# A change to a kernel

A Trainium2 kernel in raw Bass for eight cores. Each change is traced through the code before it is run; then its result is given, and at the end why.

## The inputs

From the reference program:

~~~python
kernel_name = 'mk_seq_postln_d1_jaxref_1024_76fb9e'
def setup_inputs(seed: int = 0):
    np.random.seed(seed)
    _w = jnp.asarray
    def _L0_attn_setup():
        import jax, jax.numpy as jnp
        import numpy as np
        N_HEADS = 16
        ROPE_BASE = 10000.0
        def _rope_tables(seq_len, d_head, dtype):
            inv_freq = 1.0 / ROPE_BASE ** (jnp.arange(0, d_head, 2, dtype=jnp.float32) / d_head)
            t = jnp.arange(seq_len, dtype=jnp.float32)
            freqs = t[:, None] * inv_freq[None, :]
            return (jnp.cos(freqs).astype(dtype), jnp.sin(freqs).astype(dtype))
        def _apply_rope(x, cos, sin):
            half = x.shape[-1] // 2
            x1, x2 = (x[..., :half], x[..., half:])
            return jnp.concatenate([x1 * cos - x2 * sin, x2 * cos + x1 * sin], axis=-1)
        key = jax.random.key(seed)
        k1, k2, k3 = jax.random.split(key, 3)
        d_model = 1024
        x = jax.random.normal(k1, (2, 2048, d_model), dtype=jnp.float32)
        w_qkv = jax.random.normal(k2, (d_model, 3 * d_model), dtype=jnp.float32) * d_model ** (-0.5)
        w_out = jax.random.normal(k3, (d_model, d_model), dtype=jnp.float32) * d_model ** (-0.5)
        return {'x': x, 'w_qkv': w_qkv, 'w_out': w_out}
    _L0_attn_in = _L0_attn_setup()
    def _L0_ffn_setup():
        import jax, jax.numpy as jnp
        import numpy as np
        HIDDEN = 1024
        INNER = 4096
        def _weight_quant(w):
            scale = 1.0 / jnp.clip(jnp.mean(jnp.abs(w)), 1e-05)
            wq = jnp.clip(jnp.round(w * scale), -1.0, 1.0) / scale
            return w + jax.lax.stop_gradient(wq - w)
        def _act_quant(x):
            scale = 127.0 / jnp.clip(jnp.max(jnp.abs(x), axis=-1, keepdims=True), 1e-05)
            xq = jnp.clip(jnp.round(x * scale), -128.0, 127.0) / scale
            return x + jax.lax.stop_gradient(xq - x)
        def _bitlinear(x, w):
            return jnp.einsum('bsi,oi->bso', _act_quant(x), _weight_quant(w))
        key = jax.random.key(seed)
        k0, k1, k2, k3 = jax.random.split(key, 4)
        x = jax.random.normal(k0, (4, 2048, HIDDEN), dtype=jnp.float32)
        w_gate = jax.random.normal(k1, (INNER, HIDDEN), dtype=jnp.float32) / np.sqrt(HIDDEN)
        w_up = jax.random.normal(k2, (INNER, HIDDEN), dtype=jnp.float32) / np.sqrt(HIDDEN)
        w_down = jax.random.normal(k3, (HIDDEN, INNER), dtype=jnp.float32) / np.sqrt(INNER)
        return {'x': x, 'w_gate': w_gate, 'w_up': w_up, 'w_down': w_down}
    _L0_ffn_in = _L0_ffn_setup()
    _d = {
        "L0_attn_x": _L0_attn_in["x"],
        "L0_attn_w_qkv": _L0_attn_in["w_qkv"],
        "L0_attn_w_out": _L0_attn_in["w_out"],
        "L0_ffn_w_gate": _L0_ffn_in["w_gate"],
        "L0_ffn_w_up": _L0_ffn_in["w_up"],
        "L0_ffn_w_down": _L0_ffn_in["w_down"],
    }
    _x0 = _d["L0_attn_x"]
    _d["L0_attn_x"] = jax.random.normal(jax.random.fold_in(jax.random.key(seed), 1), (8, 2048, 1024), dtype=_x0.dtype)
    del _x0
    return _d
~~~

## The kernel

This version passes the check below. Parts that the changes do not touch are left out, as marked.

~~~python
import contextlib
import numpy as np
import ml_dtypes
import concourse.bass as bass
import concourse.mybir as mybir
from concourse.bass_utils import run_bass_kernel_spmd
F32 = mybir.dt.float32
F16 = mybir.dt.float16
BF16 = mybir.dt.bfloat16
FP8 = mybir.dt.float8e4
AF = mybir.ActivationFunctionType
ALU = mybir.AluOpType
AXX = mybir.AxisListType.X
S = 2048
D = 1024
H = 16
DH = 64
NP = 8
INNER = 4096
NT = 16
NW = INNER * D
CSTAB = 25.0
UN = 2048
INV2PI = float(np.float32(1.0 / (2.0 * np.pi)))
TPI_HI = float(np.float32(2.0 * np.pi))
TPI_LO = float(np.float32(2.0 * np.pi - np.float64(np.float32(2.0 * np.pi))))
PI_CL = float(np.nextafter(np.float32(np.pi), np.float32(0.0)))
# ... lines 28 to 30 left out
CONST_VALS = [0.0, -CSTAB, 1e-5, RND16, -RND16]
NCST = 16
SB0 = 16512
SBEND = 229368
class Lane:
    def __init__(self, sem, embed):
        self.sem = sem
        self.embed = embed
        self.n = 0
        self.q = []
        self.seen = {}
    def need(self, after):
        want = []
        for tok in after:
            if tok is None:
                continue
            sem, val = tok
            if self.seen.get(sem.name, 0) >= val:
                continue
            self.seen[sem.name] = val
            want = [w for w in want if w[0].name != sem.name] + [tok]
        return want
    def do(self, fn, *after):
        self.n += 1
        self.q.append((fn, self.need(after), self.sem, 1))
        return (self.sem, self.n)
    def quiet(self, fn, *after):
        self.q.append((fn, self.need(after), None, 0))
    def dma(self, slot, out, in_, *after):
        slot.n += 16
        self.q.append((lambda e: e.dma_start(out=out, in_=in_),
                       self.need(after), slot.sem, 16))
        return (slot.sem, slot.n)
    def turn(self, slot, out, in_, *after):
        slot.n += 16
        self.q.append((lambda e: e.dma_start_transpose(out=out, in_=in_),
                       self.need(after), slot.sem, 16))
        return (slot.sem, slot.n)
# ... lines 69 to 81 left out
class Slot:
    def __init__(self, sem):
        self.sem = sem
        self.n = 0
    def tok(self):
        return (self.sem, self.n)
def build_program():
    nc = bass.Bass("TRN2", target_bir_lowering=False)
    d_x = nc.dram_tensor("x", [S, D], F32, kind="ExternalInput").ap()
    d_xu = nc.dram_tensor("xu", [8, 128, UN], F32, kind="ExternalInput").ap()
    d_wqk = nc.dram_tensor("wqk", [8, 128, UN], F32, kind="ExternalInput").ap()
    d_wv = nc.dram_tensor("wv", [4, 128, UN], F32, kind="ExternalInput").ap()
    d_wo = nc.dram_tensor("wo", [4, 128, UN], F32, kind="ExternalInput").ap()
    d_wg = nc.dram_tensor("wg", [16, 128, UN], F32, kind="ExternalInput").ap()
    d_wu = nc.dram_tensor("wu", [16, 128, UN], F32, kind="ExternalInput").ap()
    d_wd = nc.dram_tensor("wd", [16, 128, UN], F32, kind="ExternalInput").ap()
    d_cst = nc.dram_tensor("cst", [128, NCST], F32, kind="ExternalInput").ap()
    d_pos = nc.dram_tensor("pos", [128, 512], F32, kind="ExternalInput").ap()
    d_ones = nc.dram_tensor("ones", [128, 128], F32, kind="ExternalInput").ap()
    d_out = nc.dram_tensor("out", [S, D], F32, kind="ExternalOutput").ap()
    d_tern = [nc.dram_tensor(f"tern{m}", [128, 16 * UN], FP8, kind="Internal").ap()
              for m in range(2)]
    d_aor = nc.dram_tensor("aor", [NP, 128, S], BF16, kind="Internal").ap()
    d_hq = nc.dram_tensor("hqs", [NT, 128, INNER], F16, kind="Internal").ap()
    d_y1 = nc.dram_tensor("y1s", [NT, 128, D], F32, kind="Internal").ap()
    d_tab = nc.dram_tensor("tab", [3, 32, S], BF16, kind="Internal").ap()
    es = contextlib.ExitStack()
    with es:
        def sem(name):
            return es.enter_context(nc.semaphore(name))
        pe = Lane(sem("pe"), False)
        act = Lane(sem("act"), True)
        dve = Lane(sem("dve"), True)
        pool = Lane(sem("pool"), True)
        sp = Lane(sem("sp"), False)
        def slots(name, n):
            return [Slot(sem(f"{name}{i}")) for i in range(n)]
        place = {"n": 0}
        def at(name, off, shape, dt):
            place["n"] += 1
            size = int(np.prod(shape[1:])) * mybir.dt.size(dt)
            assert SB0 + off + size <= SBEND, (off, shape)
            t = nc.alloc_sbuf_tensor_at(f"{name}_{place['n']}", [shape[0], int(np.prod(shape[1:]))],
                                        dt, offset=SB0 + off)
            v = t[:]
            if len(shape) == 3:
                v = v.rearrange("p (a b) -> p a b", a=shape[1])
            if len(shape) == 4:
                v = v.rearrange("p (a b c) -> p a b c", a=shape[1], b=shape[2])
            return v
        K = 1024
# ... lines 133 to 141 left out
        O = 2208
# ... lines 143 to 154 left out
        V = at("V", o_V, [128, NT, H * DH], BF16)
        QK = [[at("QK", o_QK + (2 * b + w) * 4 * K, [128, S], BF16) for w in range(2)] for b in range(3)]
        cosT = at("cosT", o_cs, [128, S], BF16)
        sinT = at("sinT", o_cs + 4 * K, [128, S], BF16)
        E = [at("E", o_E + i * 2 * K, [128, 2, 512], BF16) for i in range(5)]
# ... lines 160 to 167 left out
        NR = 7
# ... lines 169 to 171 left out
        TG = at("TG", o_xT, [128, 8, 4096], FP8)
        TD = at("TD", o_V, [128, 32, 1024], FP8)
        TU = at("TU", o_ring, [128, 8, 4096], FP8)
        wo = at("wo", o_wqk, [128, 8, 1024], BF16)
        h = at("h", o_QK, [128, 8, 512], F32)
        y2 = [at("y2", o_QK + 16 * K, [128, 1024], F32)]
# ... lines 178 to 191 left out
        def banks(name, n=1):
            return es.enter_context(nc.psum_tensor(name, [128, n * 512], F32))[:]
        SC = [banks(f"sc_{i}", 2) for i in range(2)]
        AV = [banks(f"av_{i}") for i in range(2)]
        SU = banks("su")
        PJ = banks("pj")
        G = [SC[0][:, i * 512:(i + 1) * 512] for i in range(2)]
        U = [SC[1][:, i * 512:(i + 1) * 512] for i in range(2)]
        DN = AV
        OP = PJ
        def c_(i):
            return cst[:, i:i + 1]
# ... lines 204 to 212 left out
        def load(src, i):
            t = sp.dma(s_ring[i], ring[i], src, free[i])
            pend.append((i, t))
        def take():
            return pend.pop(0)
# ... lines 218 to 221 left out
        NK = 4
# ... lines 223 to 242 left out
        def kept(u):
            return u[0] == "B" and u[2] >= 16 - NK
        def src_of(u):
            if u[0] == "qk":
                return d_wqk[u[1]]
            return wsrc[u[1]][u[2]]
# ... lines 249 to 251 left out
        def top_up(i):
            if nload["n"] < len(allsrc):
                load(allsrc[nload["n"]], i)
                nload["n"] += 1
        for i in range(NR):
            top_up(i)
        f_hi, f_lo = c_(0), c_(1)
        a1 = dve.do(lambda e: e.tensor_scalar(tb[1], tb[0], f_hi, 0.0, ALU.mult, ALU.add), t_cst, t_pos)
        a2 = dve.do(lambda e: e.scalar_tensor_tensor(tb[2], tb[0], f_lo, tb[1], ALU.mult, ALU.add), a1)
        a3 = dve.do(lambda e: e.tensor_scalar(tb[3], tb[2], INV2PI, RND32, ALU.mult, ALU.add), a2)
        a4 = dve.do(lambda e: e.tensor_scalar(tb[4], tb[3], -RND32, 0.0, ALU.add, ALU.add), a3)
        a5 = dve.do(lambda e: e.scalar_tensor_tensor(tb[5], tb[4], -TPI_HI, tb[2], ALU.mult, ALU.add), a4)
        a6 = dve.do(lambda e: e.scalar_tensor_tensor(tb[6], tb[4], -TPI_LO, tb[5], ALU.mult, ALU.add), a5)
        a7 = dve.do(lambda e: e.tensor_scalar(tb[7], tb[6], PI_CL, -PI_CL, ALU.min, ALU.max), a6)
        b1 = act.do(lambda e: e.activation(tbb[0], tb[7], AF.Sin), a7)
        b2 = act.do(lambda e: e.activation(tbb[1], tb[7], AF.Sin, scale=-1.0), a7)
        b3 = act.do(lambda e: e.activation(tb[1], tb[7], AF.Sin, scale=0.5), a7)
        a8 = dve.do(lambda e: e.tensor_tensor(tb[3], tb[1], tb[1], ALU.mult), b3)
        a9 = dve.do(lambda e: e.tensor_scalar(tbb[2], tb[3], -2.0, 1.0, ALU.mult, ALU.add), a8)
        s_t = slots("tb", 2)
        for k, tk in ((1, b2), (0, b1), (2, a9)):
            for q in range(4):
                pool.dma(s_t[0], d_tab[k][:, q * 512:(q + 1) * 512],
                         tbb[k][q * 32:(q + 1) * 32, :], tk)
        tt = s_t[0].tok()
        for b in range(4):
            pool.dma(s_t[1], cosT[b * 32:(b + 1) * 32, :], d_tab[2], tt)
            pool.dma(s_t[1], sinT[b * 32:(b + 1) * 32, :], d_tab[0 if b % 2 else 1], tt)
        t_tab = s_t[1].tok()
        t_tabw = s_t[0].tok()
        t_onb = pool.do(lambda e: e.memset(onesb, 1.0))
        alt = {"n": 0}
        def cast(dst, i, tk, *after):
            srcap = ring[i]
            if len(dst.shape) == 3:
                srcap = srcap.rearrange("p (a b) -> p a b", a=dst.shape[1])
            alt["n"] += 1
            if alt["n"] > 7 or (alt["n"] > 2 and alt["n"] % 2 == 1):
                t = dve.do(lambda e: e.tensor_copy(dst, srcap), tk, *after)
            else:
                t = act.do(lambda e: e.activation(dst, srcap, AF.Copy), tk, *after)
            free[i] = t
            top_up(i)
            return t
        wqk_free = [None, None]
        t_wqk = {}
        t_x = {}
        t_wv = []
        nx = 0
        nv = 0
        for kd in kinds:
            i, tk = take()
            if kd == "qk":
                t_wqk[0] = cast(wqk[0], i, tk)
            elif kd == "x":
                nb, hf = nx // 2, nx % 2
                nx += 1
                t_x[(nb, hf)] = cast(xT[:, hf * 4:hf * 4 + 4, nb * 512:(nb + 1) * 512], i, tk)
            else:
                n, hf = nv // 2, nv % 2
                t_wv.append(cast(wv[:, hf * 4:hf * 4 + 4, n * 512:(n + 1) * 512], i, tk))
                nv += 1
        pj_free = {"pj": None, "su": None}
        s_sw = slots("sw", 2)
        swp_free = [None] * 2
        qk_free = [None] * 3
        t_rope = {}
        fill = []
        def proj_group(c, w, nb, bk="pj"):
            B = PJ if bk == "pj" else SU
            out = []
            for kc in range(8):
                def one(kc=kc):
                    toks = []
                    if kc == 0:
                        while c not in t_wqk:
                            bg_item()
                        toks = [t_wqk[c], t_x[(nb, 0)], t_x[(nb, 1)], pj_free[bk]]
                    cuts = ((0, 128),) if c == 0 else ((0, 64), (64, 128))
                    for a, z in cuts:
                        fn = lambda e, a=a, z=z: e.matmul(
                            B[a:z, :], wqk[c % 2][:, kc, w * 128 + a:w * 128 + z],
                            xT[:, kc, nb * 512:(nb + 1) * 512], start=(kc == 0), stop=(kc == 7))
                        if kc == 7 and z == 128:
                            t = pe.do(fn)
                        else:
                            pe.quiet(fn, *toks)
                    if kc < 7:
                        return
                    dst = QK[c % 3][w][:, nb * 512:(nb + 1) * 512]
                    t2 = act.do(lambda e: e.activation(dst, B, AF.Copy), t, qk_free[c % 3])
                    pj_free[bk] = t2
                    if w == 0 and nb == 3:
                        wqk_free[c % 2] = t
                    if nb == 3:
                        rope(c, w, t2)
                out.append(one)
            return out
        def rope(c, w, t2):
            X, W = QK[c % 3][w], swp[w]
            def swap(bs):
                for b in bs:
                    o = b ^ 1
                    pool.dma(s_sw[w], W[b * 32:(b + 1) * 32, :], X[o * 32:(o + 1) * 32, :], t2, swp_free[w])
                if bs[0]:
                    later(11 if c else 5, lambda: finish(s_sw[w].tok()))
            def finish(ts):
                r1 = dve.do(lambda e: e.tensor_tensor(W, W, sinT, ALU.mult), ts, t_tab)
                r2 = dve.do(lambda e: e.tensor_tensor(X, X, cosT, ALU.mult))
                r3 = dve.do(lambda e: e.tensor_tensor(X, X, W, ALU.add), r1, r2)
                swp_free[w] = r3
                t_rope[(c, w)] = r3
            later(1 if c == 0 else 2, lambda: swap((0, 1)))
            later(1 if c == 0 else 3, lambda: swap((2, 3)))
        clock = {"n": 0}
        todo = []
        def later(n, fn):
            todo.append((clock["n"] + n, fn))
        def tick():
            clock["n"] += 1
            due = [f for d, f in todo if d <= clock["n"]]
            todo[:] = [(d, f) for d, f in todo if d > clock["n"]]
            for f in due:
                f()
        def flush():
            while todo:
                tick()
        def pair_proj(c):
            out = []
            for w in (1, 0):
                for nb in range(4):
                    out += proj_group(c, w, nb)
            return out
        t_part = [None] * 3
        thr_due = []
        def run_thr():
            while thr_due:
                m = thr_due.pop(0)
                if t_thr[m] is None:
                    thresholds(m)
        hold = {}
        t_wo = []
        t_thr = [None] * 3
        f8n = {"n": 0}
        s_f8 = slots("f8", 4)
        f8tok = [None] * 4
        cmp_free = [None, None]
        t_tern = [[], [], []]
        t_wvdone = {}
        def bg_item():
            u = seq.pop(0)
            i, tk = hold.pop((u[1], u[2])) if kept(u) else take()
            if u[0] == "qk":
                c = u[1]
                t_wqk[c] = dve.do(lambda e: e.tensor_copy(wqk[c % 2],
                                  ring[i].rearrange("p (a b) -> p a b", a=8)), tk, wqk_free[c % 2])
                free[i] = t_wqk[c]
                later(2, lambda: top_up(i))
                return
            kind, m, n = u
            if kind == "A":
                t = dve.do(lambda e: e.tensor_reduce(part[:, m, n:n + 1], ring[i], AXX, ALU.add,
                                                     apply_absolute_value=True), tk)
                t_part[m] = t
                if n >= 16 - NK and m < 2:
                    hold[(m, n)] = (i, t)
                else:
                    free[i] = t
                    later(2, lambda: top_up(i))
                if n == 15:
                    later(3, lambda: thr_due.append(m))
                return
            while t_thr[m] is None:
                if len(fill) % 8 == 0:
                    if m not in thr_due:
                        thr_due.append(m)
                    run_thr()
                else:
                    fill.pop(0)()
            k = f8n["n"] % 2
            k4 = f8n["n"] % 4
            f8n["n"] += 1
            rs = wsc[:, m * 4:m * 4 + 1]
            t1 = dve.do(lambda e: e.tensor_scalar(cmp_[k], ring[i], rs, F8_STEP, ALU.mult, ALU.min, saturate=False),
                        tk, t_thr[m], cmp_free[k], t_wvdone["t"])
            t2 = dve.do(lambda e: e.tensor_scalar(f8o[k4], cmp_[k], -F8_STEP, 1.0 / F8_STEP,
                                                  ALU.max, ALU.mult, saturate=False),
                        t1, f8tok[k4])
            cmp_free[k] = t2
            free[i] = t2
            slot = s_f8[k4]
            f8tok[k4] = (slot.sem, slot.n + 16)
            t_tern[m].append(f8tok[k4])
            def store():
                sp.dma(slot, d_tern[m][:, n * UN:(n + 1) * UN], f8o[k4], t2)
                top_up(i)
            later(2, store)
        def thresholds(m):
            a = dve.do(lambda e: e.tensor_reduce(tiny[:, m:m + 1], part[:, m, :], AXX, ALU.add), t_part[m])
            t = pe.do(lambda e: e.matmul(PJ[:, 0:1], ones, tiny[:, m:m + 1], start=True, stop=True),
                      a, t_one, pj_free["pj"])
            me = wsc[:, m * 4 + 2:m * 4 + 3]
            t1 = dve.do(lambda e: e.tensor_scalar(me, PJ[:, 0:1], 1.0 / NW, 1e-5, ALU.mult, ALU.max), t)
            pj_free["pj"] = t1
            t2 = dve.do(lambda e: e.reciprocal(tiny[:, 8 + m:9 + m], me), t1)
            t_thr[m] = dve.do(lambda e: e.tensor_scalar(wsc[:, m * 4:m * 4 + 1], tiny[:, 8 + m:9 + m], F8_STEP, None,
                                                        ALU.mult), t2)
        VB = [SC[i // 2][:, (i % 2) * 512:(i % 2 + 1) * 512] for i in range(4)]
        vb_free = [None] * 4
# ... lines 461 to 463 left out
        for nb in range(4):
# ... lines 465 to 468 left out
            for hf in range(2):
                for tq in range(4 * nb, 4 * nb + 4):
                    b = vn % 4
                    vn += 1
                    for kc in range(8):
# ... lines 474 to 481 left out
                        else:
                            t = pe.do(fn)
                    dst = V[:, tq, hf * 512:(hf + 1) * 512]
                    sv = VB[b]
                    vb_free[b] = act.do(lambda e, dst=dst, sv=sv: e.activation(dst, sv, AF.Copy), t)
                    t_V[(tq, hf)] = vb_free[b]
                    if nb >= 1:
# ... lines 489 to 494 left out
        SC = [t.rearrange("p (a b) -> p a b", a=2) for t in SC]
        LAG = 3
        NE = 5
        steps = [(c, j, kc) for c in range(NP) for j in range(4) for kc in range(4 * j + 3)]
        def parts_of(s):
            c, j, kc = steps[s]
            if kc == 4 * j + 2:
                return [(kc, 256, 0), (kc + 1, 384, 256)]
            lo = max(0, kc - 4 * j) * 128
            return [(kc, lo, lo)]
# ... lines 505 to 510 left out
        r_free = [None, None]
        s_ao = slots("ao", 2)
        ao_last = [None, None]
        ao_tok = {}
        nfill = 0.0
        for c in range(1, NP):
            fill += pair_proj(c)
        bgdone = 0.0
        bgrate = len(seq) / float(nstep - 52)
        blk = {"n": 0}
        t_lastsc = None
        def scores(s):
            c, j, kc = steps[s]
            Q, Kt = QK[c % 3]
            out = SC[s % 2]
            toks = [t_rope[(c, 0)], t_rope[(c, 1)], t_exp.get(s - 2)]
            if s < 2:
                toks += [vb_free[2 * s], vb_free[2 * s + 1]]
            ps = parts_of(s)
            for k, lo, at_ in ps:
                for hh in range(2):
                    p0 = hh * 64
                    fn = lambda e, p0=p0, hh=hh, k=k, lo=lo, at_=at_: e.matmul(
                        out[:, hh, at_:at_ + 512 - lo], Kt[p0:p0 + 64, k * 128:(k + 1) * 128],
                        Q[p0:p0 + 64, j * 512 + lo:(j + 1) * 512], start=True, stop=True)
                    if hh == 1 and k == ps[-1][0]:
                        t = pe.do(fn)
                    else:
                        pe.quiet(fn, *toks)
                        toks = []
            Et = E[s % NE]
            more = [t_av.get(s - NE)]
            if s < NE:
                more += [t_tabw]
            a, z = ps[0][2], ps[-1][2] + 512 - ps[-1][1]
            t2 = act.do(lambda e: e.activation(Et[:, :, a:z], out[:, :, a:z], AF.Exp,
                                               bias=c_(4), scale=0.125), t, *more)
            t_exp[s] = t2
            if len(ps) == 2:
                tri = Et.rearrange("p a (b q) -> p a b q", q=256)[:, :, :, 0:128]
                t2 = pool.do(lambda e: e.affine_select(tri, tri, [[0, 2], [0, 2], [1, 128]], ALU.is_ge, 0.0,
                                                       base=0, channel_multiplier=-1), t2)
            elif kc >= 4 * j:
                tri = Et[:, :, a:a + 128]
                t2 = pool.do(lambda e: e.affine_select(tri, tri, [[0, 2], [1, 128]], ALU.is_ge, 0.0,
                                                       base=0, channel_multiplier=-1), t2)
            t_E[s] = t2
            return t
        def attend(s):
            c, j, kc = steps[s]
            n = 4 * c + j
            sp_ = kc == 4 * j + 2
            todo_ = [(0, s)] if kc == 0 else [(0, s), (1, s - 1), (1, s)] if kc == 1 else [(0, s), (1, s)]
            for what, q in todo_:
                ps = parts_of(q)
                for k, lo, at_ in ps:
                    for hh in range(2):
                        dst = (AV[n % 2], SU)[what][hh * 64:(hh + 1) * 64, lo:512]
                        w = (V[:, k, (2 * c + hh) * 64:(2 * c + hh + 1) * 64], onesb)[what]
                        end = sp_ and q == s and k == ps[-1][0]
                        fn = lambda e, hh=hh, w=w, dst=dst, q=q, k=k, lo=lo, at_=at_, end=end: e.matmul(
                            dst, w, E[q % NE][:, hh, at_:at_ + 512 - lo], start=k == 0, stop=end)
                        toks = []
                        if what == 0 and hh == 0:
                            toks = [t_E[s], t_V[(k, c // 4)], t_onb]
                            if k == 0:
                                toks += [av_free[n % 2]]
                        if what == 1 and hh == 0 and k == 0:
                            toks = [su_free]
                        if what == 1 and hh == 1 and k == ps[-1][0]:
                            t_av[q] = pe.do(fn)
                        else:
                            pe.quiet(fn, *toks)
            if sp_:
                finish_block(c, j, n, t_av[s])
        def finish_block(c, j, n, t):
            nonlocal su_free
            p = n % 2
            more = [t_tabw] if n < 2 else []
            e1 = act.do(lambda e: e.activation(Lb[p], SU, AF.Ln), t, *more)
            su_free = e1
            e2 = act.do(lambda e: e.activation(Rb[p], Lb[p], AF.Exp, scale=-1.0), e1, r_free[p])
            def norm():
                o = ao[p]
                n2 = dve.do(lambda e: e.tensor_tensor(o, AV[p], Rb[p], ALU.mult), e2, ao_last[p], *more)
                r_free[p] = n2
                av_free[p] = n2
                def store():
                    ao_tok[(c, j)] = ao_last[p] = sp.dma(s_ao[p], d_aor[c][:, j * 512:(j + 1) * 512], o, n2)
                later(2, store)
            later(4 if c < NP - 1 else 2, norm)
        s_w = slots("w2", 8)
        t_w = [[None] * 4, [None] * 4]
        def load_w(m, dst, cells, q, *after):
            n = cells // 4
            t_w[m][q] = sp.dma(s_w[4 * m + q], dst[:, n * q:n * (q + 1), :],
                                 d_tern[m][:, q * 8192:(q + 1) * 8192].rearrange(
                                     "p (a b) -> p a b", a=n), *after, *t_tern[m])
        s_in = slots("in", 4)
        s_out = slots("ot", 2)
        aot_free = [None, None]
        xt_free = [None, None]
        t_in = {}
        def load_tile(t):
            p = t % 2
            a = sp.dma(s_in[p], aot[p], d_aor.rearrange("c p s -> p c s")[:, :, t * 128:(t + 1) * 128],
                      aot_free[p], *[ao_tok[(c, t // 4)] for c in range(NP)])
            b = sp.dma(s_in[2 + p], xt[p], d_x[t * 128:(t + 1) * 128, :], xt_free[p])
            t_in[t] = (a, b)
        op_free = None
        s_xr = Slot(sem("xr"))
        s_hr = slots("hr", 4)
        xraw_free = [None]
        hraw_free = [None] * 4
        t_xraw = {}
        t_hraw = {}
        g_free = [None, None]
        u_free = [None, None]
        dn_free = [None, None]
        sg_free = [None, None]
        h_free = [None] * 8
        hq_free = [None] * 8
        xq_free = None
        xqT_free = [None, None]
        y1_free = [[], []]
        yr_free = [None, None]
        s_y1 = slots("y1", 2)
        s_yr = slots("yr", 2)
        s_hs = slots("hs", 4)
        t_y1s = {}
        t_yr = {}
        t_hs_ = {}
        LAGD = 4
        gmean, umean, dmean = wsc[:, 2:3], wsc[:, 6:7], wsc[:, 10:11]
        def col(t, i):
            k = (t % 5) * 36 + i
            return st[:, k:k + 1]
        def cols(t, i, n):
            k = (t % 5) * 36 + i
            return st[:, k:k + n]
        tk1 = {}
        t_y1 = {}
        t_xq = {}
        t_xqT = {}
        t_hq = {}
        t_hqT = {}
        t_h2 = {}
        t_hqs = {}
        bank_free = {}
        def cols2(t, i, n):
            k = (t % 2) * 20 + i
            return st2[:, k:k + n]
        t_stat = {}
        t_dn = {}
        t_hs = {}
        def outproj(t, hf, cs=range(8)):
            nonlocal op_free
            p = t % 2
            y = y1[p]
            for c in cs:
                fn = lambda e, c=c: e.matmul(OP, aot[p][:, c, :], wo[:, c, hf * 512:(hf + 1) * 512],
                                             start=(c == 0), stop=(c == 7))
                if c == 0:
                    pe.quiet(fn, t_in[t][0], *t_wo, op_free)
                elif c < 7:
                    pe.quiet(fn)
                else:
                    tm = pe.do(fn)
            if cs[-1] < 7:
                return
            a = dve.do(lambda e: e.tensor_tensor(y[:, hf * 512:(hf + 1) * 512], OP,
                                                 xt[p][:, hf * 512:(hf + 1) * 512], ALU.add),
                       tm, t_in[t][1], *y1_free[p])
            op_free = a
            b = dve.do(lambda e: e.bn_stats(cols(t, 6 * hf, 6), y[:, hf * 512:(hf + 1) * 512]), a)
            if hf == 1:
                aot_free[p] = tm
                xt_free[p] = a
                if t + 2 < NT:
                    load_tile(t + 2)
                tk1[t] = dve.do(lambda e: e.bn_aggr(cols(t, 12, 2), cols(t, 0, 12)), b)
        def norm1(t, mode):
            y = y1[t % 2]
            def rstd():
                if mode == "early":
                    a = act.do(lambda e: e.activation(col(t, 14), col(t, 13), AF.Ln, bias=c_(5)), tk1[t])
                    return act.do(lambda e: e.activation(col(t, 15), col(t, 14), AF.Exp, scale=-0.5), a)
                a = act.do(lambda e: e.activation(col(t, 14), col(t, 13), AF.Sqrt, bias=c_(5)), tk1[t])
                return dve.do(lambda e: e.reciprocal(col(t, 15), col(t, 14)), a)
            def scale(b):
                c = dve.do(lambda e: e.tensor_scalar(y, y, col(t, 12), col(t, 15), ALU.subtract, ALU.mult), b)
                t_y1s[t] = sp.dma(s_y1[t % 2], d_y1[t], y, c)
                d = dve.do(lambda e: e.tensor_reduce(col(t, 16), y, AXX, ALU.max, apply_absolute_value=True), c)
                f = dve.do(lambda e: e.tensor_scalar(col(t, 17), col(t, 16), 1e-5, 1.0 / 127.0,
                                                     ALU.max, ALU.mult), d)
                g = dve.do(lambda e: e.reciprocal(col(t, 18), col(t, 17)), f)
                dve.do(lambda e: e.tensor_tensor(col(t, 19), col(t, 17), gmean, ALU.mult))
                t_hs[t] = dve.do(lambda e: e.tensor_tensor(col(t, 20), col(t, 17), umean, ALU.mult))
                return g
            def quant(g):
                t_xq[t] = act.do(lambda e: e.activation(xq[0], y, AF.Identity, bias=c_(6), scale=col(t, 18)),
                                 g, xq_free)
                y1_free[t % 2] = [t_y1s[t], t_xq[t]]
                xturn(t)
            if mode == "early":
                later(1, lambda: done.append(scale(rstd())))
                later(5, lambda: quant(done.pop(0)))
            elif mode == "apart":
                done.append(rstd())
# ... lines 720 to 725 left out
        def xturn(t):
            nonlocal xq_free
            xq_free = t_xraw[t] = sp.turn(s_xr, xraw, xq[0], t_xq[t], xraw_free[0])
        def xtrans(t):
            o = xqT[t % 2].rearrange("p a b -> p (a b)")
            t_xqT[t] = dve.do(lambda e: e.tensor_scalar(o, xraw.rearrange("p a b -> p (a b)"), -RND16, None, ALU.add),
                              t_xraw[t], xqT_free[t % 2])
            xraw_free[0] = t_xqT[t]
        def gateup(t, n):
            b = n % 2
            x_ = xqT[t % 2]
            for dst, W, wt in ((G[b], TG, t_w[0][n // 2]), (U[b], TU, t_w[1][n // 2])):
                fr = g_free[b] if dst is G[b] else u_free[b]
                for kc in range(8):
                    fn = lambda e, kc=kc, dst=dst, W=W: e.matmul(
                        dst, x_[:, kc, :], W[:, n, kc * 512:(kc + 1) * 512],
                        start=(kc == 0), stop=(kc == 7))
                    if kc == 0:
# ... lines 744 to 748 left out
                if W is TG:
                    a = act.do(lambda e: e.activation(sg[b], G[b], AF.Silu, scale=col(t, 19)),
                               tm, t_hs[t], sg_free[b])
                    g_free[b] = a
# ... lines 753 to 761 left out
        def hquant(t, gs=range(4)):
# ... lines 763 to 771 left out
            for g in gs:
                for n in (2 * g, 2 * g + 1):
                    t_hq[n] = act.do(lambda e, n=n: e.activation(hq[:, n, :], h[:, n, :], AF.Identity,
                                                                 bias=c_(6), scale=col(t, 32)),
                                     t_hqs[t], hq_free[n])
# ... lines 777 to 780 left out
        def hturn(t, g):
            t_hraw[g] = sp.turn(s_hr[g], hraw[:, g * 8:(g + 1) * 8, :], d_hq[t][:, g * 1024:(g + 1) * 1024],
                                t_hs_[(t, g)], hraw_free[g])
        def yload(t):
            t_yr[t] = sp.dma(s_yr[t % 2], yr[t % 2], d_y1[t], t_y1s[t], yr_free[t % 2])
        def htrans(t, g):
            o = hqT[:, g * 8:(g + 1) * 8, :].rearrange("p a b -> p (a b)")
            r = hraw[:, g * 8:(g + 1) * 8, :].rearrange("p a b -> p (a b)")
            t_hqT[g] = dve.do(lambda e: e.tensor_scalar(o, r, -RND16, None, ALU.add), t_hraw[g], t_dn.get(g))
            hraw_free[g] = t_hqT[g]
            if t + 1 < NT:
                hturn(t + 1, g)
        def down(t, banks_, last=False):
            order = [(kc, hf) for kc in range(32) for hf in range(2)]
            if last:
                order = [(kc, hf) for hf in range(2) for kc in range(32)]
            tm = [None, None]
            for kc, hf in order:
                fn = lambda e, kc=kc, hf=hf: e.matmul(
                    banks_[hf], hqT[:, kc, :], TD[:, kc, hf * 512:(hf + 1) * 512],
                    start=(kc == 0), stop=(kc == 31))
                toks = []
                if kc % 8 == 0:
                    toks = [t_hqT[kc // 8], bank_free.get(id(banks_[hf]))]
                if kc % 2 == 0:
                    toks.append(t_td[kc // 2])
                if kc % 8 == 7 and (hf == 1 or kc == 31):
                    want = pe.need(toks)
                    assert not want
                    t_ = pe.do(fn)
                    if hf == 1:
                        t_dn[kc // 8] = t_
                    if kc == 31:
                        tm[hf] = t_
                else:
                    pe.quiet(fn, *toks)
            return tm
        def evac(t, banks_, tm):
            y = yr[t % 2]
            o = y2[0]
            for hf in range(2):
                sl = slice(hf * 512, (hf + 1) * 512)
                a = dve.do(lambda e, sl=sl, hf=hf: e.scalar_tensor_tensor(
                    o[:, sl], banks_[hf], dsc[:, t:t + 1], y[:, sl], ALU.mult, ALU.add),
                    tm[hf], t_yr[t], s_out[0].tok())
                bank_free[id(banks_[hf])] = a
                b = dve.do(lambda e, sl=sl, hf=hf: e.bn_stats(cols2(t, 6 * hf, 6), o[:, sl]), a)
            yr_free[t % 2] = a
            t_stat[t] = dve.do(lambda e: e.bn_aggr(cols2(t, 12, 2), cols2(t, 0, 12)), b)
        def norm2(t):
            o = y2[0]
            a = act.do(lambda e: e.activation(cols2(t, 14, 1), cols2(t, 13, 1), AF.Sqrt, bias=c_(5)), t_stat[t])
            b = dve.do(lambda e: e.reciprocal(cols2(t, 15, 1), cols2(t, 14, 1)), a)
            for hf in range(2):
                sl = slice(hf * 512, (hf + 1) * 512)
                c = dve.do(lambda e, sl=sl: e.tensor_scalar(o[:, sl], o[:, sl], cols2(t, 12, 1), cols2(t, 15, 1),
                                                            ALU.subtract, ALU.mult), b)
                sp.dma(s_out[0], d_out[t * 128:(t + 1) * 128, sl], o[:, sl], c)
        s_ds = slots("ds", 2)
        t_ds = {}
        ds_free = [None, None]
        dcmp_free = [None, None]
        t_td = {}
        t_op = {}
        def dload(i):
            t_ds[i] = sp.dma(s_ds[i % 2], dstg[i % 2], d_wd[i], ds_free[i % 2])
        def dunit(i, step):
            k = i % 2
            if step == 0:
                rs = wsc[:, 8:9]
                t_op[i] = dve.do(lambda e: e.tensor_scalar(dcmp[k], dstg[k], rs, F8_STEP, ALU.mult, ALU.min,
                                                           saturate=False), t_ds[i], t_thr[2], dcmp_free[k])
                ds_free[k] = t_op[i]
                if i + 2 < 16:
                    dload(i + 2)
            else:
                o = TD[:, 2 * i:2 * i + 2, :].rearrange("p a b -> p (a b)")
                t_td[i] = dcmp_free[k] = dve.do(lambda e: e.tensor_scalar(o, dcmp[k], -F8_STEP, 1.0 / F8_STEP,
                                                                          ALU.max, ALU.mult, saturate=False),
                                                t_op[i], end1[0])
        stage = {"tg": 0, "tu": 0, "wo": 0, "in": 0}
        wo_in = []
        def tu(q):
            load_w(1, TU, 8, q, free[q])
        def put_wo(q):
            i, tk = wo_in[q]
            t_wo.append(dve.do(lambda e: e.tensor_copy(wo[:, 2 * q:2 * q + 2, :],
                                                       ring[i].rearrange("p (a b) -> p a b", a=2)),
                               tk, *wqk_free, *swp_free))
            free[i] = t_wo[-1]
            if i < 4:
                tu(i)
        def last_pair(s):
            nonlocal op_free, xq_free
            if not stage["tg"] and not fill:
                stage["tg"] = 1
                for q in range(4):
                    later(1 + 4 * q, lambda q=q: load_w(0, TG, 8, q, wqk_free[(NP - 1) % 2]))
            if not stage["tu"] and not seq and t_thr[2] is not None:
                stage["tu"] = 1
                wo_in.extend(take() for q in range(4))
                held = [i for i, tk in wo_in]
                for n, q in enumerate(q for q in range(4) if q not in held):
                    later(2 + 3 * n, lambda q=q: tu(q))
            if stage["tu"] and not stage["wo"] and all((NP - 1, w) in t_rope for w in range(2)):
                stage["wo"] = 1
                for q in range(4):
                    later(1 + q, lambda q=q: put_wo(q))
            if stage["wo"] and not stage["in"] and len(t_wo) == 4 and (NP - 1, 0) in ao_tok:
                stage["in"] = 1
                xt_free[:] = [free[4], free[5]]
                aot_free[:] = [free[4], free[5]]
                xq_free = free[4]
                xraw_free[0] = free[5]
                ds_free[0] = free[6]
                y1_free[:] = [[cmp_free[0]], [cmp_free[1]]]
                yr_free[:] = [None, None]
                op_free = pj_free["pj"]
                load_tile(0)
                load_tile(1)
                n = 7
                for t in range(2):
                    for hf in range(2):
                        for a in range(2):
                            later(n, lambda t=t, hf=hf, a=a: outproj(t, hf, range(4 * a, 4 * a + 4)))
                            n += 1
                    if t == 0:
                        later(n, lambda: norm1(0, "early"))
                later(n + 5, lambda: xtrans(0))
                later(n + 5, lambda: norm1(1, "early"))
        skip = -1
        for s in range(nstep + LAG):
            if s < nstep:
                c, j, kc = steps[s]
                if j == 0 and kc == 0:
                    while not all((c, w) in t_rope for w in range(2)):
                        if fill and len(fill) > 64 * (NP - 1 - c):
                            fill.pop(0)()
                        tick()
                    if c > 0:
                        qk_free[(c - 1) % 3] = t_lastsc
                t_lastsc = scores(s)
                nfill += 2.7 if c == 0 else 1.78
                while fill and nfill >= 1:
                    if s == skip:
                        break
                    nfill -= 1
                    fill.pop(0)()
                    if len(fill) % 8 == 0:
                        skip = s + 1
                        break
                if len(fill) % 8 == 0:
                    run_thr()
            if s >= LAG:
                attend(s - LAG)
            tick()
            if c >= NP - 2:
                last_pair(s)
            bgdone += bgrate
            while seq and bgdone >= 1:
                bgdone -= 1
                bg_item()
        end1 = [(pe.sem, pe.n), (act.sem, act.n)]
        flush()
        assert 0 in t_xqT and 1 in t_xq
        ds_free[1] = r_free[1]
        g_free[:] = [t_exp[nstep - 2]] * 2
        u_free[:] = [t_exp[nstep - 1]] * 2
        bank_free[id(DN[0])], bank_free[id(DN[1])] = av_free
        dload(0)
        dload(1)
        for t in range(NT + LAGD):
            td = t - LAGD
            if t < NT:
                if t + 2 < NT:
                    outproj(t + 2, 0)
                if t == LAGD - 1:
                    pass
                if td >= 0:
                    yload(td)
                for n in range(8):
                    if 0 < t <= LAGD and n in (1, 2, 3):
                        hquant(t - 1, [n])
                    gateup(t, n)
                    if parts and n < 2:
                        parts.pop(0)()
                    if t < LAGD:
                        dunit(4 * t + n // 2, n % 2)
                    if n == 1 and t + 2 < NT:
                        outproj(t + 2, 1)
                    if td >= 0 and n % 2 == 0:
                        htrans(td, n // 2)
                    if n == 3 and td >= 1:
                        norm2(td - 1)
                    if n == 5 and t + 1 < NT:
                        xtrans(t + 1)
                    if n == 7 and t + 2 < NT:
                        norm1(t + 2, "apart" if t < LAGD else "whole")
                if t == LAGD - 1:
                    for g in range(4):
                        hraw_free[g] = t_op[14]
                        hturn(0, g)
                hquant(t, [0] if t < LAGD else range(4))
                if td >= 0:
                    tm = down(td, DN)
                    if t + 1 < NT:
                        evac(td, DN, tm)
                    else:
                        held = (td, DN, tm)
            else:
                B = DN if (t - NT) % 2 else G
                if t == NT:
                    bank_free[id(G[0])], bank_free[id(G[1])] = g_free
                yload(td)
                for g in range(4):
                    htrans(td, g)
                tm = down(td, B, td == NT - 1)
                evac(*held)
                norm2(held[0])
                held = (td, B, tm)
        evac(*held)
        norm2(held[0])
        block = es.enter_context(nc.Block())
        @block.sync
        def _(e):
            sp.emit(e)
            for sl in s_out:
                if sl.n:
                    e.wait_ge(sl.sem, sl.n)
        @block.tensor
        def _(e):
            pe.emit(e)
        @block.scalar
        def _(e):
            act.emit(e)
        @block.vector
        def _(e):
            dve.emit(e)
        @block.gpsimd
        def _(e):
            pool.emit(e)
    return nc
def _units(w, cols):
    kk, nn = w.shape
    per = UN // cols
    a = w.reshape(kk // 128 // per, per, 128, nn // cols, cols)
    a = a.transpose(3, 0, 2, 1, 4).reshape(-1, 128, UN)
    return np.ascontiguousarray(a)
def kernel(L0_attn_x, L0_attn_w_qkv, L0_attn_w_out, L0_ffn_w_gate, L0_ffn_w_up,
# ... lines 1030 to 1046 left out
    fr = np.tile(if64, 4)
# ... lines 1048 to 1058 left out
    for b in range(8):
        in_maps.append({
            "x": np.ascontiguousarray(x[b]), "xu": _units(x[b].T, 512),
            "wqk": wqk_u, "wv": wv_u, "wo": wo_u, "wg": wg_u, "wu": wu_u, "wd": wd_u,
            "cst": cst, "pos": np.ascontiguousarray(pos), "ones": ones,
        })
# ... lines 1065 to 1067 left out
~~~

## The check

Each version is built for the chip and then run in the instruction-level simulator with its race detector on. The run must end, and the outputs must be finite and agree with the reference within bounds. A version can fail by a data race, a semaphore race, a deadlock, NaN or inf, wrong values, a read of memory that it has not written, or a refusal by the build. The simulator fills memory that was never written with NaN and refuses most reads of bytes that still belong to an earlier tile.

## Change 1, to the kernel above

~~~diff
--- before.py
+++ after.py
@@ -339,7 +339,10 @@
                     if kc < 7:
                         return
                     dst = QK[c % 3][w][:, nb * 512:(nb + 1) * 512]
-                    t2 = act.do(lambda e: e.activation(dst, B, AF.Copy), t, qk_free[c % 3])
+                    if c == 0:
+                        t2 = act.do(lambda e: e.activation(dst, B, AF.Copy), t, qk_free[c % 3])
+                    else:
+                        t2 = dve.do(lambda e: e.tensor_copy(dst, B), t, qk_free[c % 3])
                     pj_free[bk] = t2
                     if w == 0 and nb == 3:
                         wqk_free[c % 2] = t
@@ -354,7 +357,7 @@
                     o = b ^ 1
                     pool.dma(s_sw[w], W[b * 32:(b + 1) * 32, :], X[o * 32:(o + 1) * 32, :], t2, swp_free[w])
                 if bs[0]:
-                    later(11 if c else 5, lambda: finish(s_sw[w].tok()))
+                    later(15 if c else 5, lambda: finish(s_sw[w].tok()))
             def finish(ts):
                 r1 = dve.do(lambda e: e.tensor_tensor(W, W, sinT, ALU.mult), ts, t_tab)
                 r2 = dve.do(lambda e: e.tensor_tensor(X, X, cosT, ALU.mult))
@@ -598,7 +601,7 @@
                 def store():
                     ao_tok[(c, j)] = ao_last[p] = sp.dma(s_ao[p], d_aor[c][:, j * 512:(j + 1) * 512], o, n2)
                 later(2, store)
-            later(4 if c < NP - 1 else 2, norm)
+            later(6 if c < NP - 1 else 2, norm)
         s_w = slots("w2", 8)
         t_w = [[None] * 4, [None] * 4]
         def load_w(m, dst, cells, q, *after):
@@ -873,21 +876,21 @@
         def last_pair(s):
             nonlocal op_free, xq_free
             if not stage["tg"] and not fill:
-                stage["tg"] = 1
+                stage["tg"] = 1; print("stage tg", s)
                 for q in range(4):
                     later(1 + 4 * q, lambda q=q: load_w(0, TG, 8, q, wqk_free[(NP - 1) % 2]))
             if not stage["tu"] and not seq and t_thr[2] is not None:
-                stage["tu"] = 1
+                stage["tu"] = 1; print("stage tu", s)
                 wo_in.extend(take() for q in range(4))
                 held = [i for i, tk in wo_in]
                 for n, q in enumerate(q for q in range(4) if q not in held):
                     later(2 + 3 * n, lambda q=q: tu(q))
             if stage["tu"] and not stage["wo"] and all((NP - 1, w) in t_rope for w in range(2)):
-                stage["wo"] = 1
+                stage["wo"] = 1; print("stage wo", s)
                 for q in range(4):
                     later(1 + q, lambda q=q: put_wo(q))
             if stage["wo"] and not stage["in"] and len(t_wo) == 4 and (NP - 1, 0) in ao_tok:
-                stage["in"] = 1
+                stage["in"] = 1; print("stage in", s)
                 xt_free[:] = [free[4], free[5]]
                 aot_free[:] = [free[4], free[5]]
                 xq_free = free[4]
@@ -920,7 +923,7 @@
                     if c > 0:
                         qk_free[(c - 1) % 3] = t_lastsc
                 t_lastsc = scores(s)
-                nfill += 2.7 if c == 0 else 1.78
+                nfill += 3.0 if c == 0 else 1.78
                 while fill and nfill >= 1:
                     if s == skip:
                         break
~~~

### Trace

1. The diff, in order.
- `one`: for c > 0 the copy of PJ into `QK[c % 3][w]` moves from `act` to `dve`. The tokens `t` and `qk_free[c % 3]` stay.
- `rope`: `finish` for c > 0 runs at 15 ticks instead of 11. It touches `swp[w]`, QK and `s_sw[w]`.
- `finish_block`: `norm` runs at 6 ticks instead of 4 for c < 7. It touches `AV[p]`, `Rb[p]`, `ao[p]`, `av_free[p]` and `r_free[p]`.
- `last_pair`: four prints, with the assignments kept.
- Main loop: `nfill` grows by 3.0 per step in pair 0 instead of 2.7, which moves projection items earlier.

2. Is the new copy legal? `tensor_copy(dst, B)` reads one fp32 PSUM bank and writes bf16 in SBUF. The Trainium skill's PSUM page lets VectorE read PSUM, with at most one tensor input from it; there is one. The copy waits on `t`, the group's last matmul, and `pj_free[bk] = t2` now holds a `dve` token that the next group's first matmul waits for. Closed.

3. Does rope still see all of X? `swap` DMAs wait on `t2`, now a `dve` count. The copies for nb 0 to 2 carry lower counts on the same in-order engine. `finish` waits on the full `s_sw[w]` count at r1. r2 has no token but follows r1's wait on the same queue, and that wait follows the DMAs, which follow `t2`. The copies into X are therefore complete before r2. Closed.

4. Can the 15-tick delay let a later swap reach `swp[w]` first? Ropes of one w are 64 items apart. At 3.0 per step in pair 0 that is about 21 steps, and at 1.78 it is 36. The next swap comes 2 ticks after its rope, so `finish` at 15 precedes it, and both `swp_free[w]` and `s_sw[w].tok()` are correct. If t_rope is missing at a pair's start, the `while not all(...)` loop ticks until it exists. Closed.

5. Does the faster fill write QK too early? Pair 0 has 3 + 7 + 11 + 15 = 36 steps, hence at most 108 items. Pair 3, the first to reuse QK[0], starts at item 128, during pair 1. `qk_free[0]` is set when pair 1 starts. Later pairs add 64 items per 36 steps, so pair p starts writing during pair p-2, after `qk_free` for pair p-3 is set. Closed. The last of 448 items falls in pair 6, since 108 + 64*5 = 428, so the TG stage still starts inside `c >= NP - 2`. The order of `seq` is in omitted lines and nothing is rested on it.

6. Can `norm` at 6 ticks miss a reader of `av_free`? In `attend`, for k == 0, `toks += [av_free[n % 2]]` is evaluated when the matmul is queued. `av_free[p] = n2` is set only when `norm` runs. Block n+2 writes the same bank. It must therefore be queued after `norm` of block n.

7. Counting iterations at the end of pair 0. Block (0,3) has n = 3, p = 1, and its last step is 35. `attend(s - LAG)` with LAG = 3 handles it at s = 38, and `finish_block` calls `later(6, norm)` there, before that iteration's `tick()`. That tick is the first of six, so `norm` runs in the tick at s = 43. The pair-start loop with extra ticks ran at s = 36, before this, and cannot shorten the delay.

8. Block (1,0), n = 4, has only 3 steps, 36 to 38, attended at s = 39, 40 and 41. Block (1,1), n = 5, begins with step 39, attended at s = 42. Its bank is `AV[5 % 2]` = AV[1]. At s = 42 `av_free[1]` still holds the token from block n = 1, since block 3's `norm` comes at s = 43. With the old delay of 4, `norm` ran in the tick at s = 41, one iteration ahead.

9. Does another wait order the AV[1] matmul after block 3's VectorE read? The matmul at s = 42 waits on `t_E[39]`, `t_V`, `t_onb` and the old `av_free[1]`. `su_free` from block 3 is e1, an ACT instruction reading SU, and says nothing about AV. Score matmuls wait on exp and rope tokens; projection matmuls wait on `pj_free`. Any DVE token among these was created before s = 43, while n2 is created at s = 43, so none can cover n2. The opposite direction: n2 waits on e2, `ao_last[p]` and t_tabw for early n. e2 follows block 3's PE token t, not the later matmul. VectorE work queued before n2 may happen to wait on a projection matmul issued after s = 42, which would instead order the overwrite before the read at such a boundary. Either way the protection is absent.

10. Does it recur? For every c from 0 to 6, block (c,3) ends at attend iteration F, `norm` runs at F + 5, and block (c+1,1) starts writing at F + 4. The bank is always AV[1], as 4c + 3 and 4c + 5 are odd. Other blocks have gaps: n = 4 finishes at s = 41 with `norm` at 46, and n = 6 starts at s = 49. Only the pair crossing fails, seven times. At the last crossing `norm` of (6,3) runs after that of (7,0), but those use different p.

11. What does the machine meet? The write has `start=True`, so it replaces block 3's attention sums in AV[1], possibly while VectorE reads the same bank and quadrants. The skill's PSUM page says that such an access raises a collision instead of being arbitrated. Prints add no device instruction.

12. Forecast: a TensorE write and a VectorE read of AV[1] with no ordering between them, first at the crossing from pair 0 to pair 1. Wrong attention values would be the consequence, ranked second because a race detector should report the unordered pair first. The QK copy, the rope delay and the fill rate show no fault of their own in the printed lines.

Verdict before the run: it fails with a data race (chance of passing: 4 in 100).

### Result

The version failed with a data race.

~~~text
PsumBankConflict: PSUM bank conflict (core 0): DVE READ(av_1) and the earlier PE WRITE(av_1) both use PSUM bank 5, partitions 0-31, and nothing orders them: the earlier instruction is PE instruction #838 and engine DVE is only synchronized with PE instructions through #833.
Prior Instruction I-1960 :  PE Matmult out=[dt.float32@av_1_set:[[512, 64], [1, 512]]] in=[dt.bfloat16@E_20_62_set:[[1024, 128], [1, 512]], dt.bfloat16@V_11_53_set+1152:[[16384, 128], [1, 64]]] start_tensor_calc=False stop_tensor_calc=False tile_size=(128, 64) tile_position=(0, 0) 
Current Instruction I-9260 : DVE TensorTensor wait:S[ao1]>=16 out=[dt.bfloat16@ao_30_72_set:[[512, 128], [1, 512]]] in=[dt.float32@av_1_set:[[512, 128], [1, 512]], dt.float32@Rb_28_70_set:[[512, 128], [1, 512]]] op=AluOpType.mult  update:S[dve]++1
~~~

## Trying a fix

Steps 7 to 10 found it: `S[ao1]>=16` marks the DVE read as block 3's `norm`; `V_11_53_set+1152` and `E_20` mark PE #838 as step 40, beyond #833. A repair must publish `av_free[1]` before step 39 is attended; only `j == 3` blocks need that.

~~~diff
--- before.py
+++ after.py
@@ -602,5 +602,5 @@
                     ao_tok[(c, j)] = ao_last[p] = sp.dma(s_ao[p], d_aor[c][:, j * 512:(j + 1) * 512], o, n2)
                 later(2, store)
-            later(6 if c < NP - 1 else 2, norm)
+            later(2 if c == NP - 1 else 4 if j == 3 else 6, norm)
         s_w = slots("w2", 8)
         t_w = [[None] * 4, [None] * 4]
~~~

For `j == 3`, `norm` runs in the tick at F + 3, before block (c+1,1) is attended at F + 4, so its first matmuls wait for the read. The other blocks with c < 7 keep 6 ticks, with their bank reused at F + 8 or later. No memory or count is added. The remaining risk is a second fault from the faster fill or the moved copy, through the left-out `seq`; the printed lines show none. Chance of passing: 86 in 100.

The patched version passed the check.

The pass confirms that four ticks for `j == 3` remove the reported conflict. It does not show the other six crossings failing before, and the patched version was not run on a chip. The patch cures the fault; it gives up the longer delay in seven blocks and keeps it in 21. "before step 39" fits pair 0 only: each crossing has its own first step. `attend` could instead run a pending `norm` before reading `av_free`.

## Why change 1 failed

A wait can carry only a token that exists when the instruction is queued. `attend` reads `av_free[n % 2]` at the k == 0 matmul, and `norm` publishes it later, so the order of those two build events decides. Before the change, four ticks put `norm` one iteration ahead. A chip can be harmed: no wait orders the overwrite and the read. A matmul that comes first replaces the sums, and by the PSUM page a reader that collides mostly gets wrong data.

The trace in hindsight. The forecast was right. Steps 6 to 8 decided it. Step 11 speaks of the `start=True` write; the message names a later one, `start_tensor_calc=False`, for k = 1. The result narrows step 9's doubt: nothing ordered VectorE after that write. Step 10's other six crossings were not reported; the count follows from the loop. The copy to DVE, the rope delay of 15 and the 3.0 fill rate all stand in the patched version, which supports steps 2 to 5 for the simulator, as does the delay of six in the blocks that step 10 cleared. The prints stand too and are inert. Step 4 leaves out that the 15 ticks run from the second swap, three ticks after the rope; `finish` at 18 ticks after the rope still precedes the next swap. Step 5 left the order of `seq`, in omitted lines, open.

To carry over. When a change moves a callback that publishes a buffer's free token at build time, or moves the buffer's next writer, count the iteration in which the callback runs against the iteration that queues that writer, especially where the shortest block lies between them.
